# A change to a kernel

A Trainium2 kernel in Tile. Each change is traced through the code before it is run; then its result is given, and at the end why.

## The inputs

From the reference program:

~~~python
kernel_name = 'mk_macaron_d1_jaxref_r8_9a9d88'
~~~

The reference program's inputs, by name, type and shape:

~~~text
L0_attn_X: float32 [16, 256, 256]
L0_attn_Wq: float32 [256, 512]
L0_attn_Wk: float32 [256, 256]
L0_attn_Wv: float32 [256, 256]
L0_attn_Wo: float32 [512, 256]
L0_ffn_w_norm: float32 [256]
L0_ffn_w_router: float32 [256, 32]
L0_ffn_w_gate: float32 [32, 256, 176]
L0_ffn_w_up: float32 [32, 256, 176]
L0_ffn_w_down: float32 [32, 176, 256]
L0_ffn_sw_gate: float32 [256, 704]
L0_ffn_sw_up: float32 [256, 704]
L0_ffn_sw_down: float32 [704, 256]
L0_ffn_w_shared_gate: float32 [256, 1]
~~~

## The kernel

This version passes the check below.

~~~python
from contextlib import ExitStack
import numpy as np
import concourse.bass as bass
import concourse.tile as tile
from concourse import mybir
from concourse._compat import with_exitstack
F32 = mybir.dt.float32
BF16 = mybir.dt.bfloat16
I32 = mybir.dt.int32
AF = mybir.ActivationFunctionType
ALU = mybir.AluOpType
AX = mybir.AxisListType
PSUM = bass.MemoryType.PSUM
DRAM = bass.MemoryType.DRAM
P = 128
NB, T, C = 16, 256, 256
NTOK = NB * T
NT = NTOK // P
GT = 4
NG = NT // GT
GW = GT * P
NH, NKV, HD = 16, 8, 32
E, TOPK, F = 32, 4, 176
FR = 64
FE = F - FR
FS = 704
FC = [(0, 128), (128, 128), (256, 128), (384, 128), (512, 128), (640, FR)]
CAP = 128
LN_EPS = 1e-5
RMS_EPS = 1e-6
SOFTCAP = 50.0
QK_SCALE = 256.0 ** -0.5
TINY = float(np.finfo(np.float32).tiny)
XW = C + E
ET = mybir.EngineType
ROUTE_FILL, SLOT_FILL, FIRST_FILL, EXPERT_FILL, SUM_FILL, PROJECT_FILL = 3.0, 1.7, 6.0, (2.15, 2.3), 17.0, 1.5
LAST_FILL = 8.0
MASK_FILL, ROW_FILL = 4.0, 3.2
WARM = (9, 3)
AHEAD = 3
SPARE = (0.0, 0.0, 2.0, 3.0)
LAST = 4 * (NG - 1)
PROJECT_PIECES = ((2, 1), (0, 2), (2, 1), (0, 0))
_COLS = {}
_n = 0
for _name, _w in [("ident", P), ("cos", T), ("sin", T), ("triu", P), ("iota", CAP),
                  ("ustrict", P), ("last", P), ("block", P // NT), ("slot", 1), ("spare", 1), ("base", 1)]:
    _COLS[_name] = (_n, _w)
    _n += _w
NCONST = _n
def _constants():
    k = np.zeros((P, NCONST), np.float32)
    def put(name, value):
        o, w = _COLS[name]
        k[: value.shape[0], o : o + w] = value
    put("ident", np.eye(P))
    inv = (1.0 / np.float32(10000.0) ** (np.arange(0, HD, 2).astype(np.float32) / np.float32(HD))).astype(np.float32)
    freqs = np.arange(T, dtype=np.float32)[:, None] * inv[None, :]
    emb = np.concatenate([freqs, freqs], -1)
    put("cos", np.tile(np.cos(emb).T, (P // HD, 1)))
    sign = np.where(np.arange(HD) < HD // 2, -1.0, 1.0)
    put("sin", np.tile(np.sin(emb).T * sign[:, None], (P // HD, 1)))
    put("triu", np.triu(np.ones((P, P))))
    put("iota", np.tile(np.arange(CAP) + 0.5, (P, 1)))
    p = np.arange(P)[:, None]
    blocks = np.kron(np.eye(P // NT), np.ones((NT, NT)))
    put("ustrict", blocks * np.triu(np.ones((P, P)), 1))
    put("last", np.tile(p % NT == NT - 1, (1, P)))
    put("block", p // NT == np.arange(P // NT))
    put("slot", p + 0.5)
    put("spare", p + NTOK - P)
    put("base", p % NT * P)
    return k
@with_exitstack
def macaron_kernel(ctx: ExitStack, tc: tile.TileContext, X, Wq, Wk, Wv, Wo, w_norm, w_router, w_gate, w_up,
                   w_down, sw_gate, sw_up, sw_down, w_shared_gate, consts, out):
    nc = tc.nc
    xf = X.rearrange("b t c -> (b t) c")
    of = out.rearrange("b t c -> (b t) c")
    ctx.enter_context(tc.manual_schedule(engines={ET.PE}))
    cpool = ctx.enter_context(tc.tile_pool(name="consts", bufs=1))
    dram = ctx.enter_context(tc.tile_pool(name="dram", bufs=1, space=DRAM))
    stat = ctx.enter_context(tc.tile_pool(name="stat", bufs=3))
    rows = ctx.enter_context(tc.tile_pool(name="rows", bufs=2))
    big = ctx.enter_context(tc.tile_pool(name="big", bufs=2, space=PSUM))
    ps1 = ctx.enter_context(tc.tile_pool(name="ps1", bufs=2, space=PSUM))
    kc = cpool.tile([P, NCONST], F32, name="kc")
    x = cpool.tile([P, NT, C], F32, name="x")
    def load_x(g, parts=1):
        for i in range(g * GT, (g + 1) * GT, GT // parts):
            j = i + GT // parts
            nc.sync.dma_start(x[:, i:j, :], xf[i * P : j * P, :].rearrange("(t p) c -> p t c", p=P))
    load_x(0, 2)
    nc.sync.dma_start(kc[:, 0:P], consts[:, 0:P])
    def const(name, parts=P):
        o, w = _COLS[name]
        return kc[:parts, o : o + w]
    ident = const("ident")
    cosb = const("cos").unsqueeze(1).to_broadcast([P, 2, T])
    sinb = const("sin").unsqueeze(1).to_broadcast([P, 2, T])
    slot = const("slot")
    zero = cpool.tile([P, XW], F32, name="zero")
    nc.gpsimd.memset(zero, 0.0)
    power = cpool.tile([P, GT], F32, name="power")
    nc.gpsimd.memset(power, -0.5)
    wnorm = cpool.tile([P, 2], F32, name="wnorm")
    nc.sync.dma_start(wnorm, w_norm.rearrange("(c p) -> p c", p=P))
    wr = cpool.tile([P, 2, E + 1], F32, name="wr")
    nc.sync.dma_start(wr[:, :, 0:E], w_router.rearrange("(c p) e -> p c e", p=P))
    nc.sync.dma_start(wr[:, :, E : E + 1], w_shared_gate.rearrange("(c p) e -> p c e", p=P))
    sw = cpool.tile([P, 2, 2 * FS], F32, name="sw")
    swv = [w.rearrange("(c p) f -> p c f", p=P) for w in (sw_gate, sw_up)]
    f0 = FC[-1][0]
    for s in range(2):
        nc.sync.dma_start(sw[:, :, s * f0 : (s + 1) * f0], swv[s][:, :, 0:f0])
        nc.sync.dma_start(sw[:, :, 2 * f0 + s * FR : 2 * f0 + (s + 1) * FR], swv[s][:, :, f0:FS])
    load_x(1)
    swd = cpool.tile([P, len(FC), C], F32, name="swd")
    nc.sync.dma_start(swd[:, 0:5, :], sw_down[0:640, :].rearrange("(c p) d -> p c d", p=P))
    nc.gpsimd.memset(swd[FR:P, 5, :], 0.0)
    nc.sync.dma_start(swd[0:FR, 5, :], sw_down[640:FS, :])
    for g in range(2, NG):
        load_x(g)
    nc.sync.dma_start(kc[:, P:], consts[:, P:])
    triu = cpool.tile([P, P], BF16, name="triu")
    nc.vector.tensor_copy(triu, const("triu"))
    wq = cpool.tile([P, 2, 2, 2, P], F32, name="wq")
    wk = cpool.tile([P, 2, C], F32, name="wk")
    wv = cpool.tile([P, 2, C], F32, name="wv")
    wo = cpool.tile([P, 2, 2, C], F32, name="wo")
    def load_attention():
        for c in range(2):
            for m in range(2):
                for s in range(2):
                    tc.keep_in_program_order(nc.sync.dma_start(
                        wq[:, c, m, s].rearrange("p (i d) -> p i d", d=HD),
                        Wq[c * P : (c + 1) * P, m * 256 : (m + 1) * 256]
                        .rearrange("p (i s d) -> p s i d", s=2, d=HD)[:, s],
                    ))
        for w, given in ((wk, Wk), (wv, Wv)):
            tc.keep_in_program_order(nc.sync.dma_start(w, given.rearrange("(c p) d -> p c d", p=P)))
        for m in range(2):
            for i in range(4):
                tc.keep_in_program_order(nc.sync.dma_start(
                    wo[HD * i : HD * (i + 1), m],
                    Wo.rearrange("(m i s d) c -> m i d s c", m=2, i=4, s=2)[m, i],
                ))
    ones = cpool.tile([P, HD], F32, name="ones")
    nc.gpsimd.memset(ones, 1.0)
    def warm(count):
        pw = ps1.tile([P, C], F32, tag="aux", name="pw")
        for _ in range(count):
            nc.tensor.matmul(pw, lhsT=zero[:, 0:P], rhs=zero[:, 0:C], start=True, stop=True)
    warm(WARM[0])
    xnT = cpool.tile([P, 2, NTOK], F32, name="xnT")
    mask = cpool.tile([P, E, NT], BF16, name="mask")
    gate = cpool.tile([P, NT], F32, name="gate")
    xtab, acc = [], []
    for n in range(2):
        xt_ = dram.tile([NTOK + CAP, XW], F32, name=f"xtab{n}")
        nc.sync.dma_start(xt_[NTOK:, :], zero)
        xtab.append(xt_)
        acc.append(dram.tile([NTOK + CAP, C], F32, name=f"acc{n}"))
    def clear(n):
        r = (NTOK + CAP) // P
        tc.keep_in_program_order(
            nc.sync.dma_start(
                acc[n].rearrange("(p r) d -> p r d", r=r), zero[:, 0:C].unsqueeze(1).to_broadcast([P, r, C])
            )
        )
    def moments(g):
        mv = stat.tile([P, GT, 2], F32, name="mv", bufs=5)
        for t in range(GT):
            st = stat.tile([P, 6], F32, name="st")
            nc.vector.bn_stats(st, x[:, g * GT + t, :])
            nc.vector.bn_aggr(mv[:, t, :], st)
        return mv
    def root(name, mv, scale, add):
        s = stat.tile([P, GT], F32, name=name, bufs=5)
        nc.gpsimd.tensor_scalar(s, mv[:, :, 1], scale, add, ALU.mult, ALU.add)
        nc.gpsimd.tensor_tensor(s, s, power, ALU.pow)
        return s
    def route(n, g, rows):
        mv = moments(g)
        s2 = root("s2", mv, 1.0 + RMS_EPS, RMS_EPS * LN_EPS)
        s1 = root("s1", mv, 1.0, LN_EPS)
        xa = stat.tile([P, GT], F32, name="xa", bufs=5)
        nc.gpsimd.tensor_scalar(xa, s1, 0.5, 1.0, ALU.mult, ALU.add)
        xb = stat.tile([P, GT], F32, name="xb", bufs=5)
        nc.gpsimd.tensor_mul(xb, s1, mv[:, :, 0])
        nc.gpsimd.tensor_scalar_mul(xb, xb, -0.5)
        yield 0.0
        xr = rows.tile([P, GT, XW], F32, name="xr", bufs=2 if n else 3)
        for t in range(GT):
            i = g * GT + t
            nc.vector.tensor_scalar(
                xr[:, t, 0:C], x[:, i, :], mv[:, t, 0:1], s2[:, t : t + 1], ALU.subtract, ALU.mult
            )
        yield 0.0
        def mixed():
            for t in range(GT):
                i = g * GT + t
                nc.scalar.activation(
                    x[:, i, :], x[:, i, :], AF.Identity, bias=xb[:, t : t + 1], scale=xa[:, t : t + 1]
                )
        for h in range(GT // 2):
            pt = ps1.tile([P, 2, 2, P], F32, tag="mm", name="pt")
            for j in range(2):
                t = 2 * h + j
                for c in range(2):
                    nc.tensor.transpose(pt[:, c, j, :], xr[:, t, c * P : (c + 1) * P], ident)
            i0 = (g * GT + 2 * h) * P
            for c in range(2):
                nc.scalar.activation(
                    xnT[:, c, i0 : i0 + 2 * P], pt[:, c].rearrange("p j t -> p (j t)"), AF.Identity,
                    scale=wnorm[:, c : c + 1],
                )
            yield 0.5
            if h == 0:
                if n or g:
                    mixed()
                yield 0.0
        pl = ps1.tile([P, GT, E + 1], F32, tag="mm", name="pl")
        for t in range(GT):
            i = g * GT + t
            for c in range(2):
                nc.tensor.matmul(
                    pl[:, t, :], lhsT=xnT[:, c, i * P : (i + 1) * P], rhs=wr[:, c, :], start=(c == 0), stop=(c == 1)
                )
        lg = stat.tile([P, GT, E + 1], F32, name="lg", bufs=2)
        nc.vector.tensor_copy(lg, pl)
        nc.vector.tensor_copy(gate[:, g * GT : (g + 1) * GT], lg[:, :, E])
        mx = stat.tile([P, GT, 1], F32, name="mx")
        nc.vector.tensor_reduce(mx[:, :, 0], lg[:, :, 0:E], AX.X, ALU.max)
        ex = stat.tile([P, GT, E], F32, name="ex", bufs=2)
        nc.vector.tensor_sub(ex, lg[:, :, 0:E], mx.to_broadcast([P, GT, E]))
        yield 1.9
        nc.scalar.activation(ex, ex, AF.Exp)
        if n == 0 and g == 0:
            mixed()
        yield 0.0
        tot = stat.tile([P, GT, 1], F32, name="tot")
        nc.vector.tensor_reduce(tot[:, :, 0], ex, AX.X, ALU.add)
        nc.vector.reciprocal(tot, tot)
        pr = stat.tile([P, GT, E + 4], F32, name="pr", bufs=1)
        nc.vector.memset(pr[:, :, E : E + 4], -1.0)
        nc.vector.tensor_mul(ex, ex, tot.to_broadcast([P, GT, E]))
        nc.vector.scalar_tensor_tensor(pr[:, :, 0:E], ex, TINY, ex, ALU.is_ge, ALU.mult)
        nc.gpsimd.tensor_copy(xr[:, :, C:XW], pr[:, :, 0:E])
        nc.sync.dma_start(xtab[n][g * GW : (g + 1) * GW, :].rearrange("(t p) c -> p t c", p=P), xr)
        top = stat.tile([P, GT, 8], F32, name="top")
        hit = stat.tile([P, GT, E + 4], F32, name="hit", bufs=1)
        for t in range(GT):
            nc.vector.max(top[:, t, :], pr[:, t, 0:E])
        nc.vector.memset(top[:, :, TOPK:8], -1.0)
        for t in range(GT):
            nc.vector.match_replace(hit[:, t, :], top[:, t, :], pr[:, t, :], 2.0)
        nc.vector.tensor_single_scalar(
            mask[:, :, g * GT : (g + 1) * GT], hit[:, :, 0:E].rearrange("p t e -> p e t"), 1.5, ALU.is_gt
        )
        yield 0.0
    def slots(pool, idx, q):
        EG, NI = 8, P // NT
        NB_ = EG // NI
        iota = const("iota").unsqueeze(1).to_broadcast([P, NB_, CAP])
        block = [slice(NT * i, NT * (i + 1)) for i in range(NI)]
        pc = ps1.tile([P, NB_, P], F32, tag="mm", name="pc")
        for h in range(NB_):
            for i in range(NI):
                nc.tensor.matmul(
                    pc[block[i], h, :], lhsT=mask[:, q * EG + NI * h + i, :], rhs=triu, start=True, stop=True
                )
        cum = pool.tile([P, NB_, P + 1], F32, name="cum")
        nc.scalar.copy(cum[:, :, 0:P], pc)
        nc.vector.tensor_copy(cum[:, :, P : P + 1], const("base").unsqueeze(1).to_broadcast([P, NB_, 1]))
        cnt = pool.tile([P, NB_], F32, name="cnt")
        nc.vector.tensor_copy(cnt, cum[:, :, P - 1])
        yield 0.3
        px = ps1.tile([P, NB_], F32, tag="aux", name="px")
        nc.tensor.matmul(px, lhsT=const("ustrict"), rhs=cnt, start=True, stop=True)
        lo = pool.tile([P, NB_, 1], F32, name="lo")
        nc.vector.tensor_copy(lo[:, :, 0], px)
        hi = pool.tile([P, NB_, 1], F32, name="hi")
        nc.vector.tensor_add(hi[:, :, 0], lo[:, :, 0], cnt)
        hib = pool.tile([P, NB_, NI], F32, name="hib")
        nc.vector.tensor_mul(
            hib, hi.to_broadcast([P, NB_, NI]), const("block").unsqueeze(1).to_broadcast([P, NB_, NI])
        )
        yield 0.2
        pn = ps1.tile([P, EG], F32, tag="aux", name="pn")
        nc.tensor.matmul(pn, lhsT=const("last"), rhs=hib.rearrange("p h i -> p (h i)"), start=True, stop=True)
        empty = pool.tile([P, EG], F32, name="empty")
        nc.vector.tensor_scalar(empty, pn, slot, const("spare"), ALU.is_le, ALU.mult)
        sel = pool.tile([P, NB_, CAP], F32, name="sel")
        nc.vector.tensor_tensor(sel, iota, lo.to_broadcast([P, NB_, CAP]), ALU.is_ge)
        past = pool.tile([P, NB_, CAP], F32, name="past")
        nc.vector.tensor_tensor(past, iota, hi.to_broadcast([P, NB_, CAP]), ALU.is_ge)
        nc.gpsimd.tensor_sub(sel, sel, past)
        nc.vector.tensor_add(cum[:, :, 0:P], cum[:, :, 0:P], lo.to_broadcast([P, NB_, P]))
        yield 0.2
        row = pool.tile([P, NB_, NI], F32, name="row")
        for i0 in range(0, NI, 2):
            pa = [ps1.tile([P, NB_, P + 1], F32, tag="aux", name="pa") for _ in range(2)]
            for h in range(NB_):
                for j in range(2):
                    r = block[i0 + j]
                    nc.tensor.matmul(pa[j][:, h, :], lhsT=sel[r, h, :], rhs=cum[r, h, :], start=True, stop=True)
            for j in range(2):
                at = row[:, :, i0 + j]
                le = pool.tile([P, NB_, P], F32, name="le")
                nc.vector.tensor_single_scalar(le, pa[j][:, :, 0:P], slot, ALU.is_le)
                nc.vector.tensor_reduce(at, le, AX.X, ALU.add)
                nc.vector.tensor_add(at, at, pa[j][:, :, P])
            if i0 + 2 == NI:
                nc.vector.tensor_add(idx[:, q * EG : (q + 1) * EG], row.rearrange("p h i -> p (h i)"), empty)
            yield 0.5
    def shared(pool, g, last, paired, wide):
        sg = stat.tile([P, GT], F32, name="sg")
        nc.scalar.activation(sg, gate[:, g * GT : (g + 1) * GT], AF.Tanh, scale=0.5)
        nc.vector.tensor_scalar(sg, sg, 1.0, 0.125, ALU.add, ALU.mult)
        act = pool.tile([P, len(FC), GW], F32, name="act")
        cols = slice(g * GW, (g + 1) * GW)
        rest = len(FC) - 1
        for k in range(rest + 1) if paired is None else [rest, *range(rest)]:
            f0, fw = FC[k]
            pg = big.tile([P, 2, GW], F32, tag="big", name="pg")
            at = [f0, FC[-1][0] + f0] if fw == P else [2 * f0]
            for s, w0 in enumerate(at):
                for c in range(2):
                    nc.tensor.matmul(
                        pg[:, s, :], lhsT=sw[:, c, w0 : w0 + P], rhs=xnT[:, c, cols], start=(c == 0), stop=(c == 1)
                    )
            if fw == P:
                parts = [(act[:, k, :], pg[:, 0, :], pg[:, 1, :])]
            elif paired is not None:
                halves = [(slice(h * fw, (h + 1) * fw), slice(h * GW // 2, (h + 1) * GW // 2)) for h in range(2)]
                parts = [(act[r, k, t], pg[0:fw, 0, t], pg[fw : 2 * fw, 0, t]) for r, t in halves]
            else:
                nc.scalar.activation(act[:, k, :], pg[:, 0, :], AF.Tanh, scale=0.5)
                parts = [(act[0:fw, k, :], pg[0:fw, 0, :], pg[fw : 2 * fw, 0, :])]
            for si, a, b in parts:
                if fw == P or paired is not None:
                    nc.scalar.activation(si, a, AF.Tanh, scale=0.5)
                nc.vector.scalar_tensor_tensor(si, si, 1.0, a, ALU.add, ALU.mult)
                nc.vector.tensor_mul(si, si, b)
            yield 1.7 * len(at)
        if paired is not None:
            pos = big.tile([P, 2, GW], F32, tag="big", name="pos")
            pos = [pos[:, h, 0:C] for h in range(2)]
            if wide():
                pos += [ps1.tile([P, C], F32, tag="aux", name="pos") for _ in range(2)]
            else:
                more = big.tile([P, 2, GW], F32, tag="big", name="pos")
                pos += [more[:, h, 0:C] for h in range(2)]
            pos = [pos[t % 2 * 2 + t // 2] for t in range(GT)]
            for t in (0, 2, 1, 3):
                r = slice(t // 2 * FR, (t // 2 + 1) * FR)
                nc.tensor.matmul(
                    pos[t], lhsT=act[r, rest, t * P : (t + 1) * P], rhs=paired[r, :], start=True, stop=False
                )
        for n, t in enumerate(range(GT) if paired is None else (0, 2, 1, 3)):
            i = g * GT + t
            if paired is not None:
                po = pos[t]
            else:
                po = ps1.tile([P, C], F32, tag="mm", name="po")
            for k in range(rest + 1 if paired is None else rest):
                nc.tensor.matmul(
                    po, lhsT=act[:, k, t * P : (t + 1) * P], rhs=swd[:, k, :], start=(k == 0 and paired is None),
                    stop=(k == rest if paired is None else k == rest - 1),
                )
            nc.vector.scalar_tensor_tensor(x[:, i, :], po, sg[:, t : t + 1], x[:, i, :], ALU.mult, ALU.add)
            last(i)
            yield (2.6 if paired is None else 2.1 if n else 3.4)
    def expert(pool, n, e, idx, wd):
        xg = pool.tile([P, XW], F32, name="xg", bufs=AHEAD + 3)
        nc.gpsimd.indirect_dma_start(
            out=xg, out_offset=None, in_=xtab[n],
            in_offset=bass.IndirectOffsetOnAxis(ap=idx[:, e : e + 1], axis=0),
            bounds_check=NTOK + CAP - 1, oob_is_err=True,
        )
        yield
        wgu = pool.tile([P, 2, 2 * F], F32, name="wgu", bufs=3)
        for s, w in enumerate((w_gate, w_up)):
            w = w[e].rearrange("(c p) f -> p c f", p=P)
            nc.sync.dma_start(wgu[:, :, s * FE : (s + 1) * FE], w[:, :, 0:FE])
            nc.sync.dma_start(wgu[:, :, 2 * FE + s * FR : 2 * FE + (s + 1) * FR], w[:, :, FE:F])
        nc.sync.dma_start(wd[:, 0], w_down[e, 0:FE, :])
        nc.sync.dma_start(wd[0:FR, 1], w_down[e, FE:F, :])
        pt = ps1.tile([P, 2, P], F32, tag="mm", name="pte")
        for c in range(2):
            nc.tensor.transpose(pt[:, c, :], xg[:, c * P : (c + 1) * P], ident)
        xgT = pool.tile([P, 2, P], F32, name="xgT", bufs=2)
        for c in range(2):
            nc.scalar.activation(xgT[:, c, :], pt[:, c, :], AF.Identity, scale=wnorm[:, c : c + 1])
        yield
        pg = ps1.tile([P, 3, P], F32, tag="aux", name="pge")
        for n_, w0, fw in ((0, 0, FE), (2, 2 * FE, 2 * FR), (1, FE, FE)):
            for c in range(2):
                nc.tensor.matmul(
                    pg[:fw, n_, :], lhsT=wgu[:, c, w0 : w0 + fw], rhs=xgT[:, c, :], start=(c == 0), stop=(c == 1)
                )
        si = pool.tile([FE, 2, P], F32, name="sie", bufs=2)
        a = pg[:FE].rearrange("p n t -> p t n")[:, :, 0:3:2].rearrange("p t n -> p n t")
        nc.scalar.activation(si, a, AF.Tanh, scale=0.5)
        nc.vector.scalar_tensor_tensor(si, si, 1.0, a, ALU.add, ALU.mult)
        nc.vector.tensor_mul(si[:, 0, :], si[:, 0, :], pg[:FE, 1])
        nc.vector.tensor_mul(si[:FR, 1, :], si[:FR, 1, :], pg[FR : 2 * FR, 2])
        yield
        po = ps1.tile([P, C], F32, tag="aux", name="poe")
        for k in range(2):
            nc.tensor.matmul(po, lhsT=si[:, k, :], rhs=wd[:, k, :], start=(k == 0), stop=(k == 1))
        y = pool.tile([P, C], F32, name="y", bufs=4)
        nc.vector.tensor_scalar(y, po, xg[:, C + e : C + e + 1], 0.25, ALU.mult, ALU.mult)
        nc.gpsimd.indirect_dma_start(
            out=acc[n], out_offset=bass.IndirectOffsetOnAxis(ap=idx[:, e : e + 1], axis=0),
            in_=y, in_offset=None, bounds_check=NTOK + CAP - 1, oob_is_err=True, compute_op=ALU.add,
        )
        yield
    def read_sums(pool, n, g, bufs):
        a = pool.tile([P, GT, C], F32, name="a", bufs=bufs)
        nc.sync.dma_start(a, acc[n][g * GW : (g + 1) * GW, :].rearrange("(t p) c -> p t c", p=P))
        return a
    def add_sums(g, a):
        nc.gpsimd.tensor_add(x[:, g * GT : (g + 1) * GT, :], x[:, g * GT : (g + 1) * GT, :], a)
    made = [[] for _ in range(NG)]
    def project(pool, g):
        a = read_sums(pool, 0, g, 1)
        yield 0.0
        add_sums(g, a)
        yield 0.0
        mv = moments(g)
        s1 = root("s1", mv, 1.0, LN_EPS)
        hb = stat.tile([P, GT], F32, name="hb")
        nc.gpsimd.tensor_mul(hb, s1, mv[:, :, 0])
        nc.gpsimd.tensor_scalar_mul(hb, hb, -1.0)
        yield 0.0
        for t in range(GT):
            nc.scalar.activation(
                a[:, t, :], x[:, g * GT + t, :], AF.Identity, bias=hb[:, t : t + 1], scale=s1[:, t : t + 1]
            )
        yield 0.0
        hT = pool.tile([P, 2, GW], F32, name="hT")
        for p in range(GT // 2):
            pt = ps1.tile([P, 2, 2, P], F32, tag="mm", name="pta")
            for j in range(2):
                t = 2 * p + j
                for c in range(2):
                    nc.tensor.transpose(pt[:, c, j, :], a[:, t, c * P : (c + 1) * P], ident)
            nc.scalar.copy(
                hT[:, :, 2 * p * P : 2 * (p + 1) * P].rearrange("p c (j t) -> p c j t", t=P), pt
            )
            yield 0.5
        def turned(dst, weights):
            pq = ps1.tile([P, GW], F32, tag="mm", name="pq")
            for c in range(2):
                nc.tensor.matmul(pq, lhsT=weights[:, c, :], rhs=hT[:, c, :], start=(c == 0), stop=(c == 1))
            qs = pool.tile([P, 2, T], F32, name="qs", bufs=2)
            nc.vector.stream_shuffle(
                qs.rearrange("p b t -> p (b t)"), pq, [(d + HD // 2) % HD for d in range(HD)]
            )
            dst = dst.rearrange("p (b t) -> p b t", t=T)
            nc.vector.tensor_mul(dst, pq.rearrange("p (b t) -> p b t", t=T), cosb)
            nc.gpsimd.tensor_mul(qs, qs, sinb)
            nc.gpsimd.tensor_add(dst, dst, qs)
        qT = pool.tile([P, 2, 2, GW], F32, name="qT", bufs=2)
        kT = pool.tile([P, 2, GW], F32, name="kT", bufs=2)
        made[g] += [qT, kT]
        for m in range(2):
            turned(kT[:, m, :], wk[:, :, m * P : (m + 1) * P])
            yield 1.75
            for s in range(2):
                turned(qT[:, m, s, :], wq[:, :, m, s, :])
                yield 1.75
            if m == 0:
                v = pool.tile([P, GT, NKV, HD], F32, name="v", bufs=2)
                made[g].append(v)
                for p in range(GT // 2):
                    pv = ps1.tile([P, 2, C], F32, tag="mm", name="pv")
                    for j in range(2):
                        t = 2 * p + j
                        for c in range(2):
                            nc.tensor.matmul(
                                pv[:, j, :], lhsT=hT[:, c, t * P : (t + 1) * P], rhs=wv[:, c, :], start=(c == 0),
                                stop=(c == 1),
                            )
                    nc.vector.tensor_copy(
                        v[:, 2 * p : 2 * (p + 1)].rearrange("p j h d -> p j (h d)"), pv
                    )
                    yield 1.75
    def scores(pool, u, qT, kT):
        _, b, m = u
        t0 = b * T
        made = []
        for k0, w in ((0, T), (P, P)):
            dst = pool.tile([P, 4, 2, w], F32, name=f"p{w}", bufs=2)
            sc = [big.tile([P, 2, 2 * T], F32, tag="big", name="sc") for _ in range(2)]
            for i in range(4):
                r = slice(HD * i, HD * (i + 1))
                nc.tensor.matmul(
                    sc[i // 2][:, i % 2, 0 : 2 * w].rearrange("p (s t) -> p s t", s=2),
                    lhsT=kT[r, m, t0 + k0 : t0 + k0 + P], rhs=qT[r, m, :, t0 + T - w : t0 + T],
                    start=True, stop=True,
                )
            parts = [dst[:, 2 * h : 2 * h + 2].rearrange("p j s t -> p j (s t)") for h in range(2)]
            for h in range(2):
                nc.scalar.activation(parts[h], sc[h][:, :, 0 : 2 * w], AF.Tanh, scale=QK_SCALE / SOFTCAP)
            for h in range(2):
                nc.scalar.activation(parts[h], parts[h], AF.Exp, scale=SOFTCAP)
                diag = dst[:, 2 * h : 2 * h + 2, :, 0:P].rearrange("p j s t -> p (j s) t")
                nc.gpsimd.affine_select(
                    out=diag, in_=diag, compare_op=ALU.is_ge, fill=0.0,
                    base=0, pattern=[[0, 4], [1, P]], channel_multiplier=-1,
                )
            made.append(dst)
            yield made
    def late_sums(pool, pa, pb):
        dst = pool.tile([P, 4, 2, P], F32, name="plate", bufs=1)
        nc.vector.tensor_add(dst, pa[:, :, :, P:T], pb)
        return dst
    def values(pool, u, v, pa, pb, pc, yT):
        _, b, m = u
        y = ps1.tile([P, 2, T], F32, tag="aux", name="y")
        den = ps1.tile([P, 2, T], F32, tag="aux", name="den")
        late = slice(P, T)
        va, vb = [[v[:, 2 * b + j, 4 * m + i, :] for i in range(4)] for j in range(2)]
        products = [
            (y, slice(0, T), va, pa, True, False),
            (y, late, vb, pb, False, True),
        ]
        if pc is None:
            products = [(den, slice(0, T), [ones] * 4, pa, True, False)] + products
            products += [(den, late, [ones] * 4, pb, False, True)]
        else:
            products = [(den, slice(0, P), [ones] * 4, pa[:, :, :, 0:P], True, True)] + products
            products += [(den, late, [ones] * 4, pc, True, True)]
        for dst, at, w, p, start, stop in products:
            for i in range(4):
                nc.tensor.matmul(dst[HD * i : HD * (i + 1), :, at], lhsT=w[i], rhs=p[:, i], start=start, stop=stop)
        dT = pool.tile([P, 2 * T // HD, HD], F32, name="dT")
        nc.vector.transpose(dT.rearrange("p n d -> p (n d)"), den.rearrange("p s t -> p (s t)"))
        rc = stat.tile([P, 2 * T // HD, 1], F32, name="rc")
        nc.vector.reciprocal(rc, dT[:, :, 0:1])
        rb = pool.tile([P, 2 * T // HD, HD], F32, name="rb")
        nc.vector.transpose(rb, rc.to_broadcast([P, 2 * T // HD, HD]))
        nc.vector.tensor_mul(
            yT[:, m].rearrange("p s t -> p (s t)"), y.rearrange("p s t -> p (s t)"),
            rb.rearrange("p n d -> p (n d)"),
        )
    def project_out(g, b, yT):
        for qh in range(2):
            t = g * GT + 2 * b + qh
            po = ps1.tile([P, C], F32, tag="mm", name="poa")
            for c in range(4):
                nc.tensor.matmul(
                    po, lhsT=yT[:, c // 2, c % 2, qh * P : (qh + 1) * P], rhs=wo[:, c // 2, c % 2, :],
                    start=(c == 0), stop=(c == 3),
                )
            nc.vector.tensor_add(x[:, t, :], po, x[:, t, :])
    def advance(work, count=1):
        for _ in range(count if work else 0):
            next(work, None)
    class Fill:
        def __init__(self, pool, last=lambda i: None):
            self.ready = 0
            self.done = 0
            self.left = 0.0
            self.steps = 0
            self.paired = None
            self.wide = False
            self.works = [None] * NG
            self.begin = lambda g: shared(pool, g, last, self.paired, lambda: self.wide)
        def step(self):
            if self.done >= min(self.ready, NG):
                return None
            self.works[self.done] = self.works[self.done] or self.begin(self.done)
            cost = next(self.works[self.done], None)
            if cost is None:
                self.done += 1
                self.steps = 0
                return self.step()
            self.steps += 1
            return cost
        def gates(self):
            while self.steps % (len(FC) + GT) < len(FC) and self.step() is not None:
                pass
        def take(self, us):
            self.left += us
            while self.left > 0:
                cost = self.step()
                if cost is None:
                    self.left = 0.0
                    return
                self.left -= cost
        def finish(self, groups):
            while self.done < groups and self.step() is not None:
                pass
    def feed_forward(n, pool, works, fill, routed=None):
        for g, work in works.items():
            later = [works.get(g + d) for d in range(3)]
            next(work)
            if g == 0:
                next(later[1])
            fill.take(ROUTE_FILL)
            advance(work, 2)
            advance(later[1])
            if n == 0 and g == 0:
                warm(WARM[1])
            fill.take(ROUTE_FILL)
            advance(work, 2)
            advance(later[2])
            fill.ready = g + 1
            fill.take(ROUTE_FILL)
            next(work)
        if n == 0:
            routed.close()
            clear(0)
            load_attention()
        idx = pool.tile([P, E], I32, name="idx")
        fill.take(MASK_FILL)
        with tc.tile_pool(name=f"slots{n}", bufs=4, side="right", reuse_waits="tile") as sp:
            works = [slots(sp, idx, q) for q in range(E // 8)]
            for step in range(5):
                for w in works:
                    next(w)
                    fill.take(SLOT_FILL if step < 3 else ROW_FILL)
        fill.take(FIRST_FILL)
        wds = [pool.tile([FE, 2, C], F32, name=f"wd{i}") for i in range(3)]
        for wd in wds:
            nc.gpsimd.memset(wd[FR:FE, 1, :], 0.0)
        steps = [expert(pool, n, e, idx, wds[e % 3]) for e in range(E)]
        twice = pool.tile([P, C], F32, name="twice")
        for h in range(2):
            nc.sync.dma_start(twice[h * FR : (h + 1) * FR, :], sw_down[640:FS, :])
        fill.paired = twice
        for e in range(AHEAD):
            next(steps[e])
        with tc.manual_schedule(engines={ET.Pool}):
            for e in range(E + 2):
                if e + AHEAD < E:
                    next(steps[e + AHEAD])
                for late in range(3):
                    if 0 <= e - late < E:
                        next(steps[e - late], None)
                fill.take(EXPERT_FILL[n])
    sh = ctx.enter_context(tc.tile_pool(name="shared", bufs=1))
    fill = Fill(sh)
    proj = ExitStack()
    with tc.tile_pool(name="ffn0", bufs=1) as pool:
        rows0 = ExitStack()
        xrows = rows0.enter_context(tc.tile_pool(name="rows0", bufs=3, side="right"))
        first = {g: route(0, g, xrows) for g in range(NG)}
        advance(first[0], 2)
        feed_forward(0, pool, first, fill, rows0)
        if n == 0:
            fill.paired = None
        clear(1)
        ordered = ExitStack()
        ordered.enter_context(tc.manual_schedule(engines={ET.DVE, ET.Activation, ET.Pool}))
        pp = proj.enter_context(tc.tile_pool(name="proj", bufs=1, side="right", reuse_waits="tile"))
        projects = {0: project(pp, 0)}
        next(projects[0])
        fill.take(SUM_FILL)
        advance(projects[0], 2)
        fill.take(FIRST_FILL)
        next(projects[0])
        fill.take(PROJECT_FILL)
        advance(projects[0], 2)
        fill.finish(2)
        projects[1] = project(pp, 1)
        for k in range(8):
            advance(projects[1], k in (0, 2, 4, 6))
            advance(projects[0])
            fill.take(PROJECT_FILL if k < 6 else 0.0)
        advance(projects[1], 2)
        projects[2] = project(pp, 2)
        next(projects[2])
    def store(i, tiles=1):
        nc.sync.dma_start(
            of[i * P : (i + tiles) * P, :].rearrange("(t p) c -> p t c", p=P), x[:, i : i + tiles, :]
        )
    sums, late = {}, []
    def end(i, engine=nc.vector):
        if i // GT in sums:
            engine.tensor_add(x[:, i, :], x[:, i, :], sums[i // GT][:, i % GT, :])
            store(i)
        else:
            late.append(i)
    fill2 = Fill(sh, end)
    units = [(g, b, m) for g in range(NG) for b in range(2) for m in range(2)]
    with tc.tile_pool(name="attn", bufs=1, reuse_waits="tile") as pool:
        probs, outs, routing = {}, {}, {}
        def spare_time(us):
            (fill if fill.done < NG else fill2).take(us)
        for k in range(len(units) + 2):
            g, j = divmod(k, 4)
            u = units[k] if k < len(units) else None
            mine, ahead = projects.get(g + 1), projects.get(g + 2)
            def unit_values():
                if 1 <= k <= len(units):
                    d = units[k - 1]
                    if d[2] == 0:
                        outs[d[:2]] = pool.tile([P, 2, 2, T], F32, name="yT")
                    values(pool, d, made[d[0]][2], *probs.pop(d), outs[d[:2]])
            if 1 <= k <= len(units):
                d = units[k - 1]
                probs[d].append(late_sums(pool, *probs[d]) if 1 < k <= LAST else None)
            if u:
                parts = scores(pool, u, *made[g][:2])
                next(parts)
            if k >= 2 and units[k - 2][2] == 1:
                d = units[k - 2][:2]
                project_out(*d, outs.pop(d))
            before, behind = PROJECT_PIECES[j] if k != 1 else PROJECT_PIECES[j][::-1]
            advance(mine, before)
            if k == LAST:
                fill2.step()
            if mine is None and j % 2 == 0:
                unit_values()
            if u:
                probs[u] = next(parts)
            if j == 0:
                advance(routing.get(g - 2))
            if j == 2:
                advance(routing.get(g - 2))
            if mine is not None or j % 2:
                unit_values()
            if j == 3 and k > LAST:
                advance(routing.get(g - 1))
                advance(routing.get(g - 2))
            if j == 3 and k < LAST:
                advance(ahead)
            if k == LAST - 2:
                fill2.gates()
            elif k == LAST + 4:
                fill2.step()
            elif LAST - 2 < k < LAST + 3:
                if k != LAST + 1:
                    fill2.step()
            elif not LAST - 5 <= k < LAST - 2:
                spare_time(SPARE[j])
            if j == 3 and k < LAST:
                advance(routing.get(g - 1))
                advance(routing.get(g - 2))
            advance(mine, behind)
            if j == 1 and g >= 1:
                routing[g - 1] = route(1, g - 1, rows)
                next(routing[g - 1])
                advance(routing.get(g - 2))
                fill2.ready = max(g - 1, 0)
            if j == 2:
                advance(routing.get(g - 1))
                advance(ahead)
            if j == 0:
                advance(routing.get(g - 2))
            fill.finish(min(g + 3, NG))
            if j == 3:
                advance(ahead)
            elif j < 2:
                advance(ahead)
            if j == 3 and g + 3 < NG:
                projects[g + 3] = project(pp, g + 3)
                next(projects[g + 3])
        advance(routing[NG - 2], 2)
        advance(routing[NG - 1])
        fill2.ready = NG - 1
        fill2.take(LAST_FILL)
        ordered.close()
    proj.close()
    with tc.tile_pool(name="ffn1", bufs=1, reuse_waits="tile") as pool:
        feed_forward(1, pool, {NG - 1: routing[NG - 1]}, fill2)
        begun = fill2.done
        with tc.tile_pool(name="sums", bufs=1, side="right", reuse_waits="tile") as sp:
            for g in [begun, *range(begun), *range(begun + 1, NG)]:
                sums[g] = read_sums(sp, 1, g, NG)
            for g in range(begun):
                add_sums(g, sums[g])
                store(g * GT, GT)
            for i in late:
                if i // GT >= begun:
                    end(i, nc.gpsimd)
            fill2.wide = True
            fill2.finish(NG)
_INS = ["L0_attn_X", "L0_attn_Wq", "L0_attn_Wk", "L0_attn_Wv", "L0_attn_Wo", "L0_ffn_w_norm", "L0_ffn_w_router",
        "L0_ffn_w_gate", "L0_ffn_w_up", "L0_ffn_w_down", "L0_ffn_sw_gate", "L0_ffn_sw_up", "L0_ffn_sw_down",
        "L0_ffn_w_shared_gate"]
def kernel(**inputs):
    import concourse.bacc as bacc
    from concourse.bass_utils import run_bass_kernel_spmd
    nc = bacc.Bacc("TRN2", target_bir_lowering=False, num_devices=1)
    arrays, args = {}, []
    given = {name: np.ascontiguousarray(inputs[name]) for name in _INS}
    given["constants"] = _constants()
    for name, a in given.items():
        arrays[f"in_{name}"] = a
        args.append(nc.dram_tensor(f"in_{name}", a.shape, mybir.dt.from_np(a.dtype), kind="ExternalInput").ap())
    args.append(nc.dram_tensor("out_0", (NB, T, C), F32, kind="ExternalOutput").ap())
    with tile.TileContext(nc) as tc:
        macaron_kernel(tc, *args)
    return run_bass_kernel_spmd(nc, [arrays], core_ids=[0]).results[0]["out_0"]
~~~

## The check

Each version is built for the chip and then run in the instruction-level simulator with its race detector on. The run must end, and the outputs must be finite and agree with the reference within bounds. A version can fail by a data race, a semaphore race, a deadlock, NaN or inf, wrong values, a read of memory that it has not written, or a refusal by the build. The simulator fills memory that was never written with NaN and refuses most reads of bytes that still belong to an earlier tile. Tile gives a tile its slot at its first write; tiles of one tag take their slots in the order in which the code first writes them, while other ready work may be reordered; a deadlock over slots is found when the kernel is built.

## Change 1, to the kernel above

~~~diff
--- before.py
+++ after.py
@@ -180,6 +180,7 @@
         nc.gpsimd.tensor_scalar(s, mv[:, :, 1], scale, add, ALU.mult, ALU.add)
         nc.gpsimd.tensor_tensor(s, s, power, ALU.pow)
         return s
+    turned = {}
     def route(n, g, rows):
         mv = moments(g)
         s2 = root("s2", mv, 1.0 + RMS_EPS, RMS_EPS * LN_EPS)
@@ -220,20 +221,45 @@
                 if n or g:
                     mixed()
                 yield 0.0
-        pl = ps1.tile([P, GT, E + 1], F32, tag="mm", name="pl")
-        for t in range(GT):
-            i = g * GT + t
+        if n == 0 or g == NG - 1:
+            pl = ps1.tile([P, GT, E + 1], F32, tag="mm", name="pl")
+            for t in range(GT):
+                i = g * GT + t
+                for c in range(2):
+                    nc.tensor.matmul(
+                        pl[:, t, :], lhsT=xnT[:, c, i * P : (i + 1) * P], rhs=wr[:, c, :], start=(c == 0),
+                        stop=(c == 1),
+                    )
+            lg = stat.tile([P, GT, E + 1], F32, name="lg", bufs=2)
+            nc.vector.tensor_copy(lg, pl)
+            nc.vector.tensor_copy(gate[:, g * GT : (g + 1) * GT], lg[:, :, E])
+        else:
+            plt = ps1.tile([P, P], F32, tag="mm", name="plt")
             for c in range(2):
-                nc.tensor.matmul(
-                    pl[:, t, :], lhsT=xnT[:, c, i * P : (i + 1) * P], rhs=wr[:, c, :], start=(c == 0), stop=(c == 1)
-                )
-        lg = stat.tile([P, GT, E + 1], F32, name="lg", bufs=2)
-        nc.vector.tensor_copy(lg, pl)
-        nc.vector.tensor_copy(gate[:, g * GT : (g + 1) * GT], lg[:, :, E])
+                for t in range(GT):
+                    i = g * GT + t
+                    nc.tensor.matmul(
+                        plt[E * t : E * (t + 1), :], lhsT=wr[:, c, 0:E], rhs=xnT[:, c, i * P : (i + 1) * P],
+                        start=(c == 0), stop=(c == 1),
+                    )
+            lt = turned["pool"].tile([P, P], F32, name="lt")
+            nc.scalar.copy(lt, plt)
+            yield 0.5
+            pl = ps1.tile([P, GT, E], F32, tag="mm", name="pl")
+            nc.tensor.transpose(pl.rearrange("p t e -> p (t e)"), lt, ident)
+            lg = stat.tile([P, GT, E + 1], F32, name="lg", bufs=2)
+            nc.vector.tensor_copy(lg[:, :, 0:E], pl)
         mx = stat.tile([P, GT, 1], F32, name="mx")
         nc.vector.tensor_reduce(mx[:, :, 0], lg[:, :, 0:E], AX.X, ALU.max)
         ex = stat.tile([P, GT, E], F32, name="ex", bufs=2)
         nc.vector.tensor_sub(ex, lg[:, :, 0:E], mx.to_broadcast([P, GT, E]))
+        if n and g < NG - 1:
+            for t in range(GT):
+                i = g * GT + t
+                junk = turned["pool"].tile([P, C], BF16, name="junk")
+                nc.vector.scalar_tensor_tensor(
+                    junk, xr[:, t, 0:C], 1.0, turned["gate"], ALU.mult, ALU.mult, accum_out=gate[:, i : i + 1]
+                )
         yield 1.9
         nc.scalar.activation(ex, ex, AF.Exp)
         if n == 0 and g == 0:
@@ -541,7 +567,7 @@
         nc.vector.transpose(dT.rearrange("p n d -> p (n d)"), den.rearrange("p s t -> p (s t)"))
         rc = stat.tile([P, 2 * T // HD, 1], F32, name="rc")
         nc.vector.reciprocal(rc, dT[:, :, 0:1])
-        rb = pool.tile([P, 2 * T // HD, HD], F32, name="rb")
+        rb = dT
         nc.vector.transpose(rb, rc.to_broadcast([P, 2 * T // HD, HD]))
         nc.vector.tensor_mul(
             yT[:, m].rearrange("p s t -> p (s t)"), y.rearrange("p s t -> p (s t)"),
@@ -690,6 +716,11 @@
     units = [(g, b, m) for g in range(NG) for b in range(2) for m in range(2)]
     with tc.tile_pool(name="attn", bufs=1, reuse_waits="tile") as pool:
         probs, outs, routing = {}, {}, {}
+        turned["pool"] = pool
+        turned["gate"] = pool.tile([P, C], F32, name="wg")
+        wn = pool.tile([P, 4, 2, P], F32, name="plate", bufs=1).rearrange("p i s t -> p (i s t)")[:, 0:C]
+        nc.sync.dma_start(turned["gate"], w_shared_gate.rearrange("c e -> e c").to_broadcast([P, C]))
+        nc.sync.dma_start(wn, w_norm.unsqueeze(0).to_broadcast([P, C]))
         def spare_time(us):
             (fill if fill.done < NG else fill2).take(us)
         for k in range(len(units) + 2):
@@ -725,6 +756,10 @@
                 advance(routing.get(g - 2))
             if mine is not None or j % 2:
                 unit_values()
+            if k == 2:
+                nc.vector.tensor_mul(turned["gate"], turned["gate"], wn)
+            if j == 1 and g >= 2:
+                advance(routing.get(g - 2))
             if j == 3 and k > LAST:
                 advance(routing.get(g - 1))
                 advance(routing.get(g - 2))
~~~

### Trace

1. Hunks in order.
 - `turned = {}`: a dict in `macaron_kernel`, read by `route`.
 - `route`: for n = 1 and g < 7 the logits go to `plt` [P, P] (tag "mm"), then to SBUF `lt`, then a transpose into `pl` [P, 4, 32], then `lg[:, :, 0:E]`. One `yield 0.5` is added.
 - `route`, gate: four `scalar_tensor_tensor` with `accum_out=gate[:, i : i + 1]`, output `junk` in BF16.
 - `values`: `rb = dT` replaces a tile of its own.
 - Attention set-up: `wg` tile and `wn`, a view of a tile tagged "plate" with bufs=1, each filled by a DMA.
 - Loop: `tensor_mul` of `turned["gate"]` by `wn` at k == 2, and one more `advance(routing.get(g - 2))` at j == 1.

2. Name `turned`: does the inner `def turned(dst, weights)` in `project` collide with the dict? It is local to `project`, and `route` is a sibling function, so `route` sees the dict. `turned["pool"]` is set before the loop; the first `route(1, ...)` is made at j == 1, g == 1, k = 5. No collision.

3. `plt` matmuls: `lhsT=wr[:, c, 0:E]` is 128 x 32, `rhs` is 128 x 128, output partitions 32t to 32t+31, 512 bytes, one bank. The c loop is outer, so four accumulation groups are open at once in one bank. Does a `start` of one clear another? Each group sits in its own 32-partition quadrant, and the Trainium skill's PSUM page says that the clear covers the bank times only the quadrants written, and that groups in different quadrants are independent. The output starts 0, 32, 64, 96 are the four column tiles. All four use full-height K = 128, so no differing row tiles arise. Sound.

4. Transpose back: `lt[32t+e, p]` becomes `pl[p, 32t+e]`, which is `pl[p, t, e]`. The layout agrees with `lg[:, :, 0:E]`. Column E of `lg` is unwritten on this branch; later reads are `lg[:, :, 0:E]` twice, and `gate` no longer copies `lg[:, :, E]` here. Nothing unwritten is read.

5. Gate value: the old one is the sum over c of `xr * w_norm * w_shared_gate`, since `xnT` carries `scale=wnorm`. The new one is the sum of `xr[:, t, 0:C] * 1.0 * wg`, with `wg` multiplied by `wn`. Equal up to rounding, provided the product at k == 2 precedes the first use. That use is in the seventh piece of `routing[0]`, at k = 9. The sum goes to an F32 `gate`; only `junk` is BF16. The printed lines do not show the builder's low-precision check, but the accumulator itself is F32.

6. Yields of `route(1, r)` for r < 7: moments, `xr`, h=0 twice, h=1 once, the new one, 1.9, after Exp, last: nine. Advances for r = 0: k=5 `next` (1), k=6 (2), k=7 (3), k=8 two (4, 5), k=9 the new one (6) and the one after `routing[g - 1]` is made (7), k=10 (8), k=11 (9).
 For r = 5: k=25, 26, 27 give 1 to 3, k=28 gives 4 and 5, k=29 gives 6 and 7, k=30 gives 8, k=31 gives 9 through the `k > LAST` branch.
 For r = 6: k=29, 30, 31 give 3, k=32 gives 5, k=33 (g = 8) gives 6 and 7, and `advance(routing[NG - 2], 2)` gives 8 and 9. All nine pieces run. r = 7 keeps the old eight.

7. `rb = dT`: `rc` is written from `dT[:, :, 0:1]`, then the transpose reads only `rc` and overwrites `dT`, then the multiply reads `rb`. All are DVE operations on tracked tiles; Tile orders the write after the read by its access history. The source is `rc`, so the transpose does not overlap itself. Closed by `nc.vector.transpose(rb, rc.to_broadcast(...))`.

8. Space: out goes `rb`, 16 x 32 x 4 = 2048 bytes. In come `wg` 1024, `lt` 512 and `junk` 128... corrected: `junk` is 256 x 2 = 512 bytes. The sum is 2048, so there is no growth. "plate" keeps its size 4 x 2 x 128 x 4 = 4096.

9. DMA sources: `w_shared_gate` rearranged to [1, 256] and broadcast, `w_norm.unsqueeze(0)` likewise; each writes 256 floats in 128 partitions. A source may repeat, by the DMA page. Both tiles are wholly written where read.

10. The "plate" slot. The first tile of the tag is the one behind `wn`; its first write is the DMA `nc.sync.dma_start(wn, ...)` before the loop, so it takes the only slot. The second is `dst` in `late_sums`: `dst = pool.tile([P, 4, 2, P], F32, name="plate", bufs=1)`, first written by `nc.vector.tensor_add(dst, pa[:, :, :, P:T], pb)`. When does that come? `probs[d].append(late_sums(pool, *probs[d]) if 1 < k <= LAST else None)`: at k = 0 the guard `1 <= k` fails, at k = 1 `None` is appended, at k = 2 (LAST = 28) `late_sums` is called, at the top of the trip.

11. When is `wn` last read? By `nc.vector.tensor_mul(turned["gate"], turned["gate"], wn)` under `if k == 2:`, after `unit_values()`, hence later in the same trip. So the code order on DVE in trip k = 2 is: `tensor_add` into the new plate, other DVE work (`turned` of `project`, `values`), then `tensor_mul` reading `wn`.

12. Can DVE run the multiply first? `ordered.enter_context(tc.manual_schedule(engines={ET.DVE, ET.Activation, ET.Pool}))` is open until `ordered.close()` after the loop, so DVE keeps code order. The add needs the slot, the slot is released only after all accessors of the `wn` tile, one accessor is the multiply, and the multiply stands behind the add on DVE. That is a cycle. `reuse_waits="tile"` does not add a slot, and bufs is 1. It does not depend on timing.

13. Is another outcome met sooner? An overwrite of `wn` before its read would need the slot handed over early, but the release waits for every accessor. The remaining new operands (steps 3 to 9) give no certain refusal. The cycle is present on every schedule and is found while the kernel is being built.

14. Forecast: the build should stop in a slot deadlock: the second "plate" tile, first written in `late_sums` at k = 2, waits for `wn`, whose reader comes later on the same ordered DVE stream. The other changes appear sound; the low-precision check on `junk` is the only lesser doubt.

Verdict before the run: it deadlocks (chance of passing: 4 in 100).

### Result

The version deadlocked.

~~~text
DeadlockException: Deadlock detected!
Tile a_3405 (needed by I-3406, InstDMACopy from kernel.py::448) is waiting for a slot of tag 'a' (without tag= or offset=, a tile's tag is its name) of pool 'proj' (bufs=1); all of that tag's slots are held by a_3100.
Tile plate_3246 (needed by I-3247, InstTensorTensor from kernel.py::545) is waiting for a slot of tag 'plate' (without tag= or offset=, a tile's tag is its name) of pool 'attn' (bufs=1); all of that tag's slots are held by plate_3107.
If the tiles on a line above must be live at the same time, raise bufs= for their tag or give some of them another tag.
  line 833, in kernel: with tile.TileContext(nc) as tc:
~~~

## Trying a fix

Steps 10 to 12 found it: `plate_3107`, the tile behind `wn`, holds the one slot that `plate_3246` needs at I-3247 (line 545). The multiply must precede `late_sums` on DVE; trip k = 1 does so. `a_3405` behind `a_3100` is likely only stalled work.

~~~diff
--- before.py
+++ after.py
@@ -757,5 +757,5 @@
             if mine is not None or j % 2:
                 unit_values()
-            if k == 2:
+            if k == 1:
                 nc.vector.tensor_mul(turned["gate"], turned["gate"], wn)
             if j == 1 and g >= 2:
~~~

The last read of `wn` now stands one whole trip before the first `late_sums`, so the slot is released ahead of the add on the ordered DVE stream. It waits only for two DMAs issued before the loop, and the product still precedes its first use at k = 9. No tile or byte is added. The remaining risk is a fault in the new gate sums or the turned logits that the deadlock hid; the recount of pieces speaks against one. Chance of passing: 88 in 100.

The patched version passed the check.

The run bears out the cause: with the multiply a trip earlier the build finishes, and the outputs agree within bounds; the patched version was not run on a chip. The patch cures the fault and gives up no part of the change. One phrase is too narrow: "It waits only for two DMAs issued before the loop" leaves out the earlier DVE work, behind which the multiply also stands. The phrase "one whole trip before" says too much: the multiply stands after `unit_values()` in trip k = 1 and the first `late_sums` at the top of trip k = 2, so only the rest of trip k = 1 lies between them, which is enough. The pass shows `a_3405` needed no mending of its own.

## Why change 1 failed

A slot is freed only after all accessors of its tile, by Tile's release scheme, and `tc.manual_schedule` lets no later DVE read overtake a waiting write. Before the change the tag "plate" served `late_sums` alone: `values` reads each sum later in the same trip, so every tile's last read stood before the next trip's first write, and one slot was enough.

On a chip. The build stops while the instructions are being ordered, so no program exists and nothing reaches a chip.

The trace in hindsight. The forecast of the trace was right, and steps 10 to 12 decided it. The pass settles the open doubt about low precision on `junk`, since the patched version keeps that line.

To carry over. When a temporary borrows a tag with one slot, compare its last read with the first write of the tag's next tile in code order. Where both stand on one engine held to program order, that read must come first; where they stand on different engines, the read must not wait, directly or through other work, for that write.
